# A change to a kernel

A Trainium2 kernel in raw Bass. Each change is traced through the code before it is run; then its result is given, and at the end why.

## The inputs

From the reference program:

~~~python
kernel_name = 'mk_seq_postln_d1_jaxref_r8_6734e9'
~~~

The reference program's inputs, by name, type and shape:

~~~text
L0_attn_x: float32 [8, 256, 128]
L0_attn_Wq: float32 [128, 128]
L0_attn_bq: float32 [128]
L0_attn_Wk: float32 [128, 8]
L0_attn_bk: float32 [8]
L0_attn_Wv: float32 [128, 8]
L0_attn_bv: float32 [8]
L0_attn_Wo: float32 [128, 128]
L0_attn_bo: float32 [128]
L0_ffn_g1: float32 [128]
L0_ffn_g2: float32 [128]
L0_ffn_wq: float32 [128, 1024]
L0_ffn_wk: float32 [128, 256]
L0_ffn_wv: float32 [128, 256]
L0_ffn_wo: float32 [1024, 128]
L0_ffn_router_w: float32 [128, 8]
L0_ffn_router_b: float32 [8]
L0_ffn_w1: float32 [8, 128, 256]
L0_ffn_w2: float32 [8, 128, 256]
L0_ffn_w3: float32 [8, 256, 128]
~~~

## The kernel

This version passes the check below. Parts that the changes do not touch are left out, as marked.

~~~python
from contextlib import ExitStack
import numpy as np
import concourse.bass as bass
from concourse import mybir
F32 = mybir.dt.float32
F32R = mybir.dt.float32r
BF16 = mybir.dt.bfloat16
ALU = mybir.AluOpType
ACT = mybir.ActivationFunctionType
AX = mybir.AxisListType
P = 128
NB, T, C = 8, 256, 128
NT = T // P
NTILES = NB * NT
H = 16
DA = C // H
DB = 64
HKV = 4
G = H // HKV
E, HID = 8, 256
CAP = NB * T // E
EPS_LN, EPS_RMS = 1e-5, 1e-6
NEG = -1e30
NG = 512
QA = DA * (H + 1)
QB = (H + HKV) * DB
DIAG0, OFF, DIAG1 = 0, 1, 2
BLOCKS = {DIAG0: (0, 0), OFF: (0, 1), DIAG1: (1, 1)}
CHUNKS = [(DIAG0, 0), (DIAG0, 1), (OFF, 0), (DIAG1, 0), (OFF, 1), (DIAG1, 1)]
NCH = len(CHUNKS)
PM_A = [("P", "xT")] + [("M", f"m{i}") for i in range(6)] + [("P", "qkv")] \
    + [("M", f"m{i}") for i in range(6, 12)] + [("M", "nmT"), ("P", "qT"), ("P", "kT0"), ("P", "kT1")]
ST_A = [("S", "pv0"), ("T", "wo0"), ("T", "wo1"), ("S", "pv1")]
PM_B = [("M", f"m{i}") for i in range(4)] + [("P", "xT"), ("M", "m4"), ("M", "m5"), ("M", "m6"), ("M", "m7")] \
# ... lines 35 to 37 left out
ST_B = [("S", f"pv{i}") for i in range(6)] + [("T", "wo0"), ("T", "wo1"), ("S", "pv6"), ("S", "pv7"),
                                              ("T", "xfT"), ("T", "lg")]
AHEAD = {"P": 2, "M": 1, "S": 0, "T": -1}
FULL = 1
class Ring:
    def __init__(self, order, before=0):
        assert len(order) % 2 == 0
        self.order, self.before = order, before
    def active(self, step):
        return [use for stage, use in self.order if 0 <= step + AHEAD[stage] < NB]
    def index(self, step, use):
        at = step if isinstance(step, int) else FULL
        ahead = self.before + sum(len(self.active(i)) for i in range(-2, at))
        return ahead + self.active(at).index(use), 0 if isinstance(step, int) else step - FULL
    def bank(self, step, use):
        return self.index(step, use)[0] % 2
    def full(self, step, use):
        fixed, more = self.index(step, use)
        return more * len(self.order) + (fixed + 1)
    def freed(self, step, use):
        fixed, more = self.index(step, use)
        return more * (len(self.order) // 2) + fixed // 2
    def total(self):
        return self.before + NB * len(self.order)
RING_PM_A, RING_ST_A = Ring(PM_A), Ring(ST_A)
RING_PM_B, RING_ST_B = Ring(PM_B, RING_PM_A.total()), Ring(ST_B, RING_ST_A.total())
def consts():
    pos = np.arange(T, dtype=np.float32).reshape(NT, P)
    def freq(d, n):
        return (np.float32(1.0) / np.float32(10000.0) ** (np.arange(0, d, 2, dtype=np.float32) / np.float32(d)))
# ... lines 68 to 78 left out
    iota = np.tile(np.arange(E, dtype=np.float32), (P, 1))
# ... lines 80 to 86 left out
ROT = NT * DA * 2 + NT * DB * 2
CF_ID, CF_ROT, CF_IOTA, CF_DOWN, CF_ONES = 0, P, P + ROT, P + ROT + E, P + ROT + 2 * E
CF = CF_ONES + P
CB_ID, CB_ADD, CB_QMASK, CB_KMASK, CB_ONES, CB_TRI = (P * i for i in range(6))
CB = 6 * P
WB_IN = 16 * 8
CHAIN_A, CHAIN_B = 2 * NT + 4, 2 + 4
R96 = 3 * 4 * DA
HK = HID // P
GT = NG // P
NGROUPS = NB * T // NG
CHAIN_F = 2 * GT + 3 + 3 * 4
W_IN = 16 * 9
def build(nc, x, Wq, bq, Wk, bk, Wv, bv, Wo, bo, g1, g2, wq, wk, wv, wo, router_w, router_b,
          w1, w2, w3, cf, cb, out):
    with ExitStack() as ctx:
        inv_dram = nc.dram_tensor("inv_dram", (2 * H, P), F32, kind="Internal").ap()
        def sb(name, shape, dt=F32):
            return ctx.enter_context(nc.sbuf_tensor(name, shape, dt))
        def psum(name, shape):
            return ctx.enter_context(nc.psum_tensor(name, shape, F32))
        def sem(name):
            return ctx.enter_context(nc.semaphore(name))
        ps_st = psum("ps_st", [P, 2, 2, 512])
# ... lines 111 to 141 left out
        xf_all = x_all
        xfT_all = sb("xfT_all", [P, NTILES * P])
        lg_all = sb("lg_all", [P, NTILES, E])
        xs = [sb(f"xs{u}", [P, NT, C]) for u in range(2)]
        xT = [sb(f"xT{u}", [P, T]) for u in range(2)]
        qbuf = [sb(f"qbuf{u}", [P, H * T], F32R) for u in range(2)]
        q96 = [b[0:R96, 0:4 * T].rearrange("p (b t) -> p b t", b=4) for b in qbuf]
        qhi = [b[:, 0:H // 2 * T].rearrange("p (j t) -> p j t", j=H // 2) for b in qbuf]
        qlo = [b[:, H // 2 * T:].rearrange("p (j t) -> p j t", j=H // 2) for b in qbuf]
        kbuf = [sb(f"kbuf{u}", [P, 4 * T + HKV // 2 * T], F32R) for u in range(2)]
        k96 = [b[0:R96, 0:4 * T].rearrange("p (a t) -> p a t", a=4) for b in kbuf]
        kdiag = [b[:, 0:4 * T].rearrange("p (j b t) -> p j b t", j=HKV // 2, b=2) for b in kbuf]
        klo = [b[:, 4 * T:].rearrange("p (j t) -> p j t", j=HKV // 2) for b in kbuf]
        pt = sb("pt", [P, 3, H, P])
        nrow = sb("nrow", [P, H, T], BF16)
        negmax = sb("negmax", [2 * H, P], BF16)
        rmax = sb("rmax", [P, NT * H])
        qkr = sb("qkr", [P, NT, QB + HKV * DB])
        prod = sb("prod", [P, 2, 512])
        qh = sb("qh", [P, T], F32R)
        ql = sb("ql", [P, T], F32R)
        khr = sb("khr", [P, NT, DA], F32R)
        kz = sb("kz", [P, NT, 4 * (R96 + DA)])
        va = [sb(f"va{u}", [P, NT, 4, 2, 4 * DA]) for u in range(2)]
        vb = [sb(f"vb{u}", [P, NT, HKV, 2 * DB]) for u in range(2)]
        pvb = [sb(f"pvb{u}", [P, 2, NT, HKV // 2, 512]) for u in range(2)]
        flat0, flat1 = (b[:, :, :, :, :].rearrange("p a b c d -> p (a b c d)") for b in pvb)
        pvs = flat0[0:8 * DA, 0:NT * 512].rearrange("p (t c) -> p t c", t=NT)
        ora, ords = flat0[:, 1024:1024 + T], flat0[:, 1280:1280 + T]
        w1s, w2s = (flat0[:, E * HID * i:E * HID * (i + 1)].rearrange("p (e n) -> p e n", e=E) for i in range(2))
        w3s = flat1[:, 0:E * HID // P * C].rearrange("p (e k c) -> p e k c", e=E, k=HID // P)
        sums = sb("sums", [2 * H, P])
        oT = sb("oT", [P, NT, HKV // 2, G, P])
        y = sb("y", [P, NT, C])
        stat = sb("stat", [P, NT, 6])
        mv = sb("mv", [P, NT, 2])
        junk = sb("junk", [P, NT, C])
        xn = sb("xn", [P, NT, C])
        xf = sb("xf", [P, NT, C])
        xfT = sb("xfT", [P, T])
        class Root:
            def __init__(self, name):
                self.ss, self.v, self.ln, self.r0, self.a, self.r = (
                    sb(f"{name}_{x}", [P, NT]) for x in ("ss", "v", "ln", "r0", "a", "r"))
        root_p, root_t = Root("root_p"), Root("root_t")
        top = sb("top", [P, 2, NTILES])
        oh = sb("oh", [P, 2, NTILES, E])
        oh_b = sb("oh_b", [P, 2, NTILES, E], BF16)
        rt = sb("rt", [P, 2, NTILES, E])
        ru = sb("ru", [P, 4, NTILES])
# ... lines 192 to 203 left out
        fmv = sb("fmv", [P, GT, 2])
        froot = sb("froot", [P, 3, GT])
        oh_in, e_in, cnt_in, chain_r = sem("oh_in"), sem("e_in"), sem("cnt_in"), sem("chain_r")
        up_full = sem("up_full")
        a_in = sem("a_in")
        prod_e = sem("prod_e")
        hid_in = sem("hid_in")
        down_full = sem("down_full")
        acc0_in, acc_in = sem("acc0_in"), sem("acc_in")
        chain_f, fin_in = sem("chain_f"), sem("fin_in")
        inv_sb = sem("inv_sb")
        oTa = oT[:, 0, 0, 0:2, :].rearrange("p g c -> p (g c)")
        def groups(eng, body):
            body(0)
            with eng.Fori(1, NGROUPS) as j:
                body(j)
        w_in = sem("w_in")
        wb_in = sem("wb_in")
        wc_in = sem("wc_in")
        wo_in = sem("wo_in")
        x0_in, x_in = sem("x0_in"), sem("x_in")
        prep = sem("prep")
        zeroed = sem("zeroed")
        pm_full, st_full = sem("pm_full"), sem("st_full")
        pm_free = [sem("pm_free0"), sem("pm_free1")]
        st_free = [sem("st_free0"), sem("st_free1")]
        sc_full = sem("sc_full")
        probs = sem("probs")
        xs_in = sem("xs_in")
        xn_in = sem("xn_in")
        prod_in = sem("prod_in")
        rot_in = sem("rot_in")
        add_in = sem("add_in")
        v_in = sem("v_in")
        hi_in = sem("hi_in")
        kz_in = sem("kz_in")
        chain_k = sem("chain_k")
# ... lines 241 to 254 left out
        xf_in = sem("xf_in")
        xfa_in = sem("xfa_in")
        out_dma = sem("out_dma")
        def tiles(ap, n):
            return ap[:, bass.ds(n * NT, NT), :]
        def emptied(eng, ring, step, use):
            free = pm_free if ring in (RING_PM_A, RING_PM_B) else st_free
            eng.wait_ge(free[ring.bank(step, use)], ring.freed(step, use) + 1)
        def some(value):
            return not isinstance(value, int) or value > 0
        def pipeline(eng, step):
            def one(s, u):
                step(s, u, {x for x, a in AHEAD.items() if not isinstance(s, int) or 0 <= s + a < NB})
            for s in range(-2, FULL):
                one(s, s % 2)
            with eng.Fori(0, (NB - 2 - FULL) // 2) as j:
                one(2 * j + FULL, FULL % 2)
                one(2 * j + (FULL + 1), 1 - FULL % 2)
            for s in range(FULL + 2 * ((NB - 2 - FULL) // 2), NB + 1):
                one(s, s % 2)
        block = ctx.enter_context(nc.Block())
        @block.sync
        def _(sp):
            nc.sync.dma_start(cft[:, :], cf).then_inc(w_in, 16)
            nc.sync.dma_start(wa_raw[:, 0:C], Wq).then_inc(w_in, 16)
            nc.sync.dma_start(wa_raw[:, C:C + DA], Wk).then_inc(w_in, 16)
            nc.sync.dma_start(wa_raw[:, C + DA:], Wv).then_inc(w_in, 16)
            nc.sync.dma_start(cbt[:, :], cb).then_inc(w_in, 16)
            for i, b in enumerate((bq, bk, bv)):
                lo = [0, C, C + DA][i]
                nc.sync.dma_start(ba_raw[:, lo:lo + b.shape[0]], b[None, :]).then_inc(w_in, 16)
            nc.sync.dma_start(boa[:, :], bo[None, :]).then_inc(w_in, 16)
            def row_of_max(ring, s):
                emptied(sp, ring, s, "nmT")
                for t in range(NT):
                    nc.sync.dma_start(nrow[0:1, :, P * t:P * (t + 1)],
                                      negmax[H * t:H * (t + 1), :]).then_inc(n_dma, 16)
            def step_a(s, u, on):
# ... lines 293 to 300 left out
                if "P" in on:
                    emptied(sp, RING_PM_A, s, "qT")
                    for i, part in enumerate((qh, qh, ql)):
                        nc.sync.dma_start(q96[u][4 * DA * i:4 * DA * (i + 1), :, :].bitcast(F32),
                                          part[:, :].bitcast(F32)).then_inc(q_dma, 16)
            for q in range(4):
                rows = 4 * DA
                nc.sync.dma_start(woa[rows * q:rows * (q + 1), :],
                                  Wo[rows * q:rows * (q + 1), :].rearrange("(h d) c -> d h c", d=DA)) \
                    .then_inc(wo_in, 16)
            pipeline(sp, step_a)
            def step_b(s, u, on):
                if "T" in on:
                    sp.wait_ge(inv_sb, s)
                    nc.sync.dma_start(inv_dram, sums[:, :]).then_inc(i_dma, 16)
                    sp.wait_ge(i_dma, 16 * s)
                    for b in range(2):
                        nc.sync.dma_start(oT[DB * b:DB * (b + 1)].rearrange("p t k g c -> p (t k g c)"),
                                          inv_dram[H * b:H * (b + 1), :].rearrange("(o h) c -> o (h c)", o=1)
                                          .broadcast_to([DB, H * P])) \
                            .then_inc(b_dma, 16)
                if "M" in on:
                    row_of_max(RING_PM_B, s)
                if "S" in on:
                    emptied(sp, RING_ST_B, s, "pv7")
                    for b in range(2):
                        lone = DB * (1 - b)
                        nc.sync.dma_start(sums[H * b:H * (b + 1), :],
                                          pvb[u][lone:lone + 1, b].rearrange("o t j c -> o (t j c)")) \
                            .then_inc(s_dma, 16)
            pipeline(sp, step_b)
            sp.wait_ge(oT_in, NB + NB - 1)
            nc.sync.dma_start(w1s, w1.rearrange("e c h -> c e h")).then_inc(wc_in, 16)
            nc.sync.dma_start(w2s, w2.rearrange("e c h -> c e h")).then_inc(wc_in, 16)
            sp.wait_ge(oT_in, NB + NB)
            nc.sync.dma_start(w3s, w3.rearrange("e (k p) c -> p e k c", p=P)).then_inc(wc_in, 16)
            def store(j):
                sp.wait_ge(fin_in, j + 1)
                nc.sync.dma_start(out.rearrange("b (t p) c -> p (b t) c", p=P)[:, bass.ds(j * GT, GT), :],
                                  yout[:, :, :]).then_inc(out_dma, 16)
            groups(sp, store)
            sp.wait_ge(out_dma, 16 * NGROUPS)
        @block.gpsimd
        def _(pool):
            nc.gpsimd.memset(kz[:, :, :], 0.0).then_inc(zeroed, 1)
            for u in range(2):
                nc.gpsimd.memset(va[u][:, :, :, :, :], 0.0).then_inc(zeroed, 1)
            pool.wait_ge(zeroed, 3)
            for u in range(2):
                for q in range(4):
                    nc.gpsimd.memset(va[u][:, :, q, 1, DA * q:DA * (q + 1)], 1.0)
                nc.gpsimd.memset(vb[u][:, :, :, :], 1.0).then_inc(prep, 1)
            pool.wait_ge(w_in, W_IN)
            nc.gpsimd.tensor_copy(nrow[:, :, :].rearrange("p h (t c) -> p (h t) c", t=NT),
                                  kmask.unsqueeze(1).broadcast_to([P, H * NT, P])).then_inc(prep, 1)
            def step_a(s, u, on):
                if "P" in on:
                    n = s + 2
                    if some(n - 1):
                        pool.wait_ge(rot_in, n - 1)
                    pool.wait_ge(*(x0_in, 16) if isinstance(n, int) and n == 0 else (x_in, 16))
                    nc.gpsimd.tensor_copy(xs[u][:, :, :], tiles(x_all, n)).then_inc(xs_in, 1)
            pipeline(pool, step_a)
            def step_b(s, u, on):
                n, m = s + 2, s - 1
                if "P" in on:
                    if some(n - 1):
                        pool.wait_ge(xn_in, n - 1)
                    nc.gpsimd.tensor_copy(xs[u][:, :, :], tiles(x1_all, n)).then_inc(xs_in, 1)
                if "T" in on:
                    pool.wait_ge(b_dma, 32 * s)
                    for b in range(2):
                        if "P" in on:
                            pool.wait_ge(xs_in, NB + n + 1)
                        else:
                            pool.wait_ge(v_in, NB)
                            pool.wait_ge(xfa_in, m)
                        for t in range(NT):
                            half = slice(DB * b, DB * (b + 1))
                            ins = nc.gpsimd.tensor_tensor(
                                oT[half, t], pvb[1 - u][half, b, t, :, :].rearrange("p k (g c) -> p k g c", g=G),
                                oT[half, t], ALU.mult)
                    ins.then_inc(oT_in, 1)
                    pool.wait_ge(oT_in, NB + s)
                def add_rotary(t):
                    for i in range(3):
                        emptied(pool, RING_PM_B, s, f"qkv{t}{i}")
                        w = 512 if i < 2 else HKV * DB
                        part = qkr[:, t, 512 * i:512 * i + w]
                        nc.gpsimd.tensor_tensor(part, part, prod[:, (3 * t + i) % 2, 0:w], ALU.add) \
                            .then_inc(add_in, 1)
                if "P" in on:
                    add_rotary(0)
                    add_rotary(1)
                if "P" in on:
                    pool.wait_ge(pm_full, RING_PM_B.full(s, "qkT00"))
                if "T" in on:
                    pool.wait_ge(xf_in, m + 1)
                    nc.gpsimd.tensor_copy(tiles(xf_all, m), xf[:, :, :])
                    emptied(pool, RING_ST_B, s, "xfT")
                    nc.gpsimd.tensor_copy(xfT_all[:, bass.ds(m * T, T)], xfT[:, :]).then_inc(xfa_in, 1)
                if "P" in on:
                    for b in range(2):
                        for t in range(NT):
                            v = qkr[:, t, QB:].rearrange("p (k b d) -> p k b d", b=2, d=DB)[:, :, b, :]
                            ins = nc.gpsimd.tensor_copy(vb[u][:, t, b::2, DB * b:DB * (b + 1)], v)
                    ins.then_inc(v_in, 1)
            pool.wait_ge(x1_in, NB)
            for u in range(2):
                nc.gpsimd.memset(kdiag[u][:, :, :, :].bitcast(F32), 0.0).then_inc(zeroed, 1)
            pipeline(pool, step_b)
        @block.tensor
        def _(pe):
            def pm(ring, s, use):
                b, f = ring.bank(s, use), ring.freed(s, use)
                if some(f):
                    pe.wait_ge(pm_free[b], f)
                return ps_pm[:, b, :]
            def st(ring, s, use):
                b, f = ring.bank(s, use), ring.freed(s, use)
                if some(f):
                    pe.wait_ge(st_free[b], f)
                return ps_o[:, b, :]
            def mask_rows(ring, s, i):
                o = pm(ring, s, f"m{i}")
                heads = 4 if i < 4 else 2
                o = o.rearrange("p (h k) -> p h k", h=heads)
                nc.tensor.matmul(o[:, :, P * (i >= 4):], ident_b, qmask.unsqueeze(1).broadcast_to([P, heads, P]),
                                 start=True, stop=False, skip_group_check=True)
                return o
            def max_rows(ring, s):
                o = pm(ring, s, "nmT")
                emptied(pe, ring, s, "m11")
                nc.tensor.transpose(o[0:NT * H, 0:P], rmax[:, :], ident).then_inc(pm_full, 1)
            def key_scores(count, c, products):
                kind, half = CHUNKS[c]
# ... lines 437 to 440 left out
                for b in range(2):
                    o = ps_st[:, c % 2, b, :].rearrange("p (h t) -> p h t", h=4)
                    hs = slice(8 * half + 4 * b, 8 * half + 4 * b + 4)
                    for i, (k, q) in enumerate(products(hs, kt, qt)):
                        nc.tensor.matmul(o, k, q, start=i == 0, stop=False)
                    row = nrow[:, hs, P * qt:P * (qt + 1)]
                    if kind == OFF:
                        mm = nc.tensor.matmul(o, ones_b, row[0:1], start=False, stop=True)
                    else:
                        mm = nc.tensor.matmul(o, add_row, row, start=False, stop=True)
                mm.then_inc(sc_full, 1)
            def turn_x(ring, s, src):
                o = pm(ring, s, "xT")
                for t in range(NT):
                    mm = nc.tensor.transpose(o[:, P * t:P * (t + 1)], src[:, t, :], ident)
                mm.then_inc(pm_full, 1)
            pe.wait_ge(prep, 5)
            pe.wait_ge(w_in, W_IN)
            def step_a(s, u, on):
                n = s + 2
                def project_out():
                    if "T" in on:
                        for t in range(NT):
                            o = st(RING_ST_A, s, f"wo{t}")
                            if t == 0:
                                pe.wait_ge(oT_in, s)
                            pe.wait_ge(wo_in, 64)
                            nc.tensor.matmul(o[:, 0:C], oTa[:, P * t:P * (t + 1)], woa[:, :],
                                             start=True, stop=False)
                            nc.tensor.matmul(o[:, 0:C], ones_f[0:1], boa[:, :],
                                             start=False, stop=True).then_inc(st_full, 1)
                def scores(c):
                    if "S" in on:
                        key_scores(s, c, lambda hs, kt, qt: [(k96[u][:, hs.start // 4, P * kt:P * (kt + 1)],
                                                              q96[u][:, :, P * qt:P * (qt + 1)])])
                def values(qt):
                    if "S" in on:
                        o = st(RING_ST_A, s, f"pv{qt}")[0:8 * DA, :].rearrange("p (h t) -> p h t", h=4)
                        pe.wait_ge(probs, s * NCH + (2 if qt == 0 else NCH))
                        blocks = [(DIAG0, 0)] if qt == 0 else [(OFF, 0), (DIAG1, 1)]
                        for i, (kind, kt) in enumerate(blocks):
                            for q in range(4):
                                mm = nc.tensor.matmul(o, va[u][:, kt, q, :, :].rearrange("p k c -> p (k c)"),
                                                      pt[:, kind, 4 * q:4 * q + 4, :], start=i + q == 0,
                                                      stop=i == len(blocks) - 1 and q == 3)
                        mm.then_inc(st_full, 1)
                def project():
                    if "P" in on:
                        o = pm(RING_PM_A, s, "qkv")
                        emptied(pe, RING_PM_A, s, "xT")
                        k = QA + DA
                        for t in range(NT):
                            nc.tensor.matmul(o[:, k * t:k * (t + 1)], xT[u][:, P * t:P * (t + 1)], wa[:, :],
                                             start=True, stop=False)
                            mm = nc.tensor.matmul(o[:, k * t:k * (t + 1)], ones_f[0:1], ba[:, :],
                                                  start=False, stop=True)
                        mm.then_inc(pm_full, 1)
                def turn_qk():
                    if "P" in on:
                        o = pm(RING_PM_A, s, "qT")
                        pe.wait_ge(rot_in, n + 1)
                        for t in range(NT):
                            mm = nc.tensor.transpose(o[:, P * t:P * (t + 1)], qkr[:, t, 0:C], ident)
                        mm.then_inc(pm_full, 1)
                        pe.wait_ge(kz_in, n + 1)
                        for i in range(2):
                            o = pm(RING_PM_A, s, f"kT{i}")
                            for h in range(2):
                                for t in range(NT):
                                    lo = R96 * (2 * i + h)
                                    mm = nc.tensor.transpose(o[0:R96, T * h + P * t:T * h + P * (t + 1)],
                                                             kz[:, t, lo:lo + R96], ident)
                            mm.then_inc(pm_full, 1)
                def maxima(lo, hi):
                    if "M" in on:
                        if lo == 0:
                            pe.wait_ge(q_dma, 48 * (s + 2))
                            if "P" not in on:
                                emptied(pe, RING_PM_A, s - 1, "kT1")
                        for i in range(lo, hi):
                            o = mask_rows(RING_PM_A, s, i)
                            q, k = (q96[1 - u][:, i, 0:P], k96[1 - u][:, :, 0:P]) if i < 4 else \
                                (q96[1 - u][:, (i - 4) // 2, P:], k96[1 - u][:, 2 * (i % 2):2 * (i % 2) + 2, :])
                            nc.tensor.matmul(o, q, k, start=False, stop=True, skip_group_check=True) \
                                .then_inc(pm_full, 1)
# ... lines 526 to 550 left out
            def step_b(s, u, on):
                n = s + 2
                def scores(c):
                    def products(hs, kt, qt):
                        hk = hs.start // G
                        half, pair = slice(DB * (hk % 2), DB * (hk % 2 + 1)), hk // 2
                        kk, qq = slice(P * kt, P * (kt + 1)), slice(P * qt, P * (qt + 1))
                        kh, kl = kdiag[u][half, pair, hk % 2, kk], klo[u][half, pair, kk]
                        qh, ql = qhi[u][half, pair::2, qq], qlo[u][half, pair::2, qq]
                        return [(kh, qh), (kl, qh), (kh, ql)]
                    if "S" in on:
                        key_scores(s + NB, c, products)
                def maxima(lo, hi):
                    if "M" in on:
                        for i in range(lo, hi):
# ... lines 566 to 571 left out
                            else:
                                mm = nc.tensor.matmul(o, qhi[1 - u][:, i - 4, P:], kdiag[1 - u][:, i % 2, :, :],
                                                      start=False, stop=True, skip_group_check=True)
                            mm.then_inc(pm_full, 1)
                def values(lo, hi):
                    for i in range(lo, hi) if "S" in on else ():
                        qt, hk = i // HKV, i % HKV
                        o = st(RING_ST_B, s, f"pv{i}")
                        pe.wait_ge(probs, (s + NB) * NCH + (1, 2, 4, NCH)[2 * qt + hk // 2])
                        blocks = [(DIAG0, 0)] if qt == 0 else [(OFF, 0), (DIAG1, 1)]
                        for j, (kind, kt) in enumerate(blocks):
                            mm = nc.tensor.matmul(o.rearrange("p (h t) -> p h t", h=G), vb[u][:, kt, hk, :],
                                                  pt[:, kind, G * hk:G * (hk + 1), :], start=j == 0,
                                                  stop=j == len(blocks) - 1)
                        mm.then_inc(st_full, 1)
                def project(t):
                    if "P" in on:
                        if t == 0:
                            emptied(pe, RING_PM_B, s, "xT")
                        for i in range(3):
                            o = pm(RING_PM_B, s, f"qkv{t}{i}")
                            nc.tensor.matmul(o, xT[u][:, P * t:P * (t + 1)], wqkv[:, 512 * i:512 * (i + 1)],
                                             start=True, stop=True).then_inc(pm_full, 1)
                def turn_qk(t):
                    for i in range(3) if "P" in on else ():
                        o = pm(RING_PM_B, s, f"qkT{t}{i}")
                        pe.wait_ge(add_in, 6 * n + (3 * t + i + 1))
                        for j in range(4 if i < 2 else 2):
                            mm = nc.tensor.transpose(o[:, P * j:P * (j + 1)],
                                                     qkr[:, t, 512 * i + P * j:512 * i + P * (j + 1)], ident)
                        mm.then_inc(pm_full, 1)
                def project_out():
                    for t in range(NT) if "T" in on else ():
                        o = st(RING_ST_B, s, f"wo{t}")
                        if t == 0:
                            pe.wait_ge(oT_in, NB + s)
                        for j in range(H // 2):
                            mm = nc.tensor.matmul(o[:, 0:C], oT[:, t, j % 2, j // 2, :], wob[:, j, :],
                                                  start=j == 0, stop=j == H // 2 - 1)
                        mm.then_inc(st_full, 1)
                if "S" in on:
                    pe.wait_ge(n_dma, 32 * (NB + s + 1))
# ... lines 614 to 639 left out
                if "T" in on:
                    o = st(RING_ST_B, s, "xfT")
                    pe.wait_ge(xf_in, s)
                    for t in range(NT):
                        mm = nc.tensor.transpose(o[:, P * t:P * (t + 1)], xf[:, t, :], ident)
                    mm.then_inc(st_full, 1)
                turn_qk(0)
                if "T" in on:
                    o = st(RING_ST_B, s, "lg")
                    emptied(pe, RING_ST_B, s, "xfT")
                    for t in range(NT):
                        nc.tensor.matmul(o[:, E * t:E * (t + 1)], xfT[:, P * t:P * (t + 1)], rw[:, :],
                                         start=True, stop=False)
                        mm = nc.tensor.matmul(o[:, E * t:E * (t + 1)], ones_f[0:1], rb[:, :],
                                              start=False, stop=True)
                    mm.then_inc(st_full, 1)
                turn_qk(1)
            pe.wait_ge(wb_in, WB_IN)
            pipeline(pe, step_b)
            def counts():
                pe.wait_ge(oh_in, 1)
                o = ps_o[:, 0, 0:2 * NTILES * E].rearrange("p (k t e) -> p k t e", k=2, t=NTILES)
                nc.tensor.matmul(o, tri, oh_b[:, :, :, :], start=True, stop=False, skip_group_check=True)
                for i in range(NTILES - 1):
                    mm = nc.tensor.matmul(o[:, :, i + 1:, :], cbt[:, CB_ONES:CB_ONES + P],
                                          oh_b[:, :, i, :].unsqueeze(2).broadcast_to([P, 2, NTILES - 1 - i, E]),
                                          start=False, stop=i == NTILES - 2, skip_group_check=True)
                mm.then_inc(cnt_in, 1)
            def group(j):
                xg = xfT_all[:, bass.ds(j * NG, NG)]
                def up(e):
                    for k in range(HK):
                        i = HK * e + k
                        need = j * (E * HK) + (i - 1)
                        if some(need):
                            pe.wait_ge(prod_e, need)
                        nc.tensor.matmul(ps_st[:, i % 2, 0, :], w1s[:, e, P * k:P * (k + 1)], xg, start=True, stop=True)
                        nc.tensor.matmul(ps_st[:, i % 2, 1, :], w2s[:, e, P * k:P * (k + 1)], xg,
                                         start=True, stop=True).then_inc(up_full, 1)
                def down(e):
                    pe.wait_ge(hid_in, j * (E * HK) + HK * (e + 1))
                    need = j * E + (e - 1)
                    if some(need):
                        pe.wait_ge(acc_in, need)
                    for t in range(GT):
                        for k in range(HK):
                            mm = nc.tensor.matmul(ps_pm[:, e % 2, C * t:C * (t + 1)], hid[:, e % 2, k, P * t:P * (t + 1)],
                                                  w3s[:, e, k, :], start=k == 0, stop=k == HK - 1)
                    mm.then_inc(down_full, 1)
                up(0)
                for e in range(E):
                    if e + 1 < E:
                        up(e + 1)
                    down(e)
            pe.wait_ge(xfa_in, NB)
            counts()
            pe.wait_ge(wc_in, 48)
            groups(pe, group)
        @block.vector
        def _(dve):
            def newton(root, chain, at):
                nc.vector.tensor_tensor(root.a[:, :], root.r0[:, :], root.r0[:, :], ALU.mult).then_inc(chain, 1)
                dve.wait_ge(chain, at + 1)
                nc.vector.tensor_tensor(root.a[:, :], root.a[:, :], root.v[:, :], ALU.mult).then_inc(chain, 1)
                dve.wait_ge(chain, at + 2)
                nc.vector.tensor_scalar(root.a[:, :], root.a[:, :], -0.5, 1.5, ALU.mult, ALU.add).then_inc(chain, 1)
                dve.wait_ge(chain, at + 3)
                nc.vector.tensor_tensor(root.r[:, :], root.r0[:, :], root.a[:, :], ALU.mult).then_inc(chain, 1)
                dve.wait_ge(chain, at + 4)
            def mean_square(src, root, chain, at, var):
                for t in range(NT):
                    nc.vector.tensor_tensor_reduce(junk[:, t, :], src[:, t, :], src[:, t, :], 1.0, 0.0, ALU.mult,
                                                   ALU.add, root.ss[:, t:t + 1]).then_inc(chain, 1)
                dve.wait_ge(chain, at + 2)
                nc.vector.tensor_scalar(root.v[:, :], root.ss[:, :], 1.0 / C, EPS_RMS, ALU.mult, ALU.add) \
                    .then_inc(var, 1)
# ... lines 716 to 720 left out
            def reduce_rows(ring, s, lo, hi, heads_of):
                for i in range(lo, hi):
                    b = ring.bank(s, f"m{i}")
                    dve.wait_ge(pm_full, ring.full(s, f"m{i}"))
                    nc.vector.tensor_reduce(heads_of(i), ps_pm[:, b, :].rearrange("p (h k) -> p h k", h=4 if i < 4 else 2),
                                            AX.X, ALU.max).then_inc(pm_free[b], 1)
            def step_a(s, u, on):
                n, m = s + 2, s - 1
                def heads(i):
                    r = rmax.rearrange("p (t a b) -> p t a b", t=NT, a=4)
                    return r[:, 0, :, i] if i < 4 else r[:, 1, 2 * (i % 2):2 * (i % 2) + 2, (i - 4) // 2]
                def maxima(lo, hi):
                    if "M" in on:
                        reduce_rows(RING_PM_A, s, lo, hi, heads)
# ... lines 735 to 744 left out
                            def cols(ap, at):
                                return ap[:, t, 0:C].rearrange("p (a d b) -> p a d b", a=4, d=DA)[:, :, at:at + hi - lo, :]
# ... lines 747 to 766 left out
                def split():
                    if "P" not in on:
                        return
                    b = RING_PM_A.bank(s, "qT")
                    dve.wait_ge(hi_in, n + 1)
                    for q in range(4):
                        nc.vector.tensor_copy(va[u][:, :, q, 0, DA * q:DA * (q + 1)], qkr[:, :, QA:QA + DA])
                    nc.vector.tensor_tensor(ql[:, :], ps_pm[:, b, 0:T], qh[:, :].bitcast(F32), ALU.subtract) \
                        .then_inc(pm_free[b], 1)
                def normalise():
                    if "T" not in on:
                        return
                    dve.wait_ge(o_dma, 64 * s)
                    nc.vector.reciprocal(ords[:, :], ords[:, :]).then_inc(inv_in, 1)
                    dve.wait_ge(inv_in, s)
                    nc.vector.tensor_tensor(oTa, ora[:, :], ords[:, :], ALU.mult).then_inc(oT_in, 1)
# ... lines 783 to 801 left out
                def layernorm():
                    if "T" not in on:
                        return
                    dve.wait_ge(r0_t, m + 1)
                    newton(root_t, chain_t, CHAIN_A * m + 2 * NT)
                    for t in range(NT):
                        ins = nc.vector.tensor_scalar(tiles(x1_all, m)[:, t, :], y[:, t, :], mv[:, t, 0:1],
                                                      root_t.r[:, t:t + 1], ALU.subtract, ALU.mult)
                    ins.then_inc(x1_in, 1)
# ... lines 811 to 820 left out
            def step_b(s, u, on):
                n, m = s + 2, s - 1
                def heads(i):
                    r = rmax.rearrange("p (t k g) -> p t k g", t=NT, k=HKV)
                    return r[:, 0, :, i] if i < 4 else r[:, 1, 2 * (i % 2):2 * (i % 2) + 2, (i - 4) // 2]
                def maxima(lo, hi):
                    if "M" in on:
                        reduce_rows(RING_PM_B, s, lo, hi, heads)
# ... lines 829 to 837 left out
                        def heads(ap, lo, hi):
                            return ap.rearrange("p (h d) -> p h d", h=nh)[:, :, lo:hi]
                        def tab(k, lo, hi):
                            return rot_b[:, k, t, lo:hi].unsqueeze(1).broadcast_to([P, nh, hi - lo])
# ... lines 842 to 894 left out
                if "T" in on:
                    dve.wait_ge(r0_t, NB + m + 1)
                    newton(root_t, chain_t, CHAIN_A * NB + CHAIN_B * m + 2)
                    if some(m):
                        dve.wait_ge(xfa_in, m)
                    for t in range(NT):
                        ins = nc.vector.scalar_tensor_tensor(xf[:, t, :], y[:, t, :], root_t.r[:, t:t + 1],
# ... lines 902 to 912 left out
            def route():
                at = [0]
                def link(ins):
                    at[0] += 1
                    ins.then_inc(chain_r, 1)
                    dve.wait_ge(chain_r, at[0])
                def per_expert(ap):
                    return ap.unsqueeze(2).broadcast_to([P, NTILES, E])
                def per_tile(ap):
                    return ap.unsqueeze(1).broadcast_to([P, NTILES, E])
                TT, V = nc.vector.tensor_tensor, nc.vector
# ... lines 924 to 936 left out
                link(V.tensor_copy(oh_b[:, :, :, :], oh[:, :, :, :]))
                V.tensor_tensor(ru[:, 1], top[:, 1, :], top[:, 0, :], ALU.subtract).then_inc(oh_in, 1)
                dve.wait_ge(e_in, 1)
                link(V.tensor_scalar(ru[:, 3], ru[:, 2], 1.0, None, ALU.add))
                link(V.reciprocal(score[:, 0], ru[:, 3]))
                link(TT(score[:, 1], ru[:, 2], score[:, 0], ALU.mult))
                dve.wait_ge(cnt_in, 1)
                cnt = ps_o[:, 0, 0:2 * NTILES * E].rearrange("p (k t e) -> p k t e", k=2, t=NTILES)
                link(V.tensor_copy(rt[:, 0], cnt[:, 0]))
                link(TT(rt[:, 1], rt[:, 0], cnt[:, 1], ALU.add))
                for k in range(2):
                    link(V.scalar_tensor_tensor(oh[:, k], rt[:, k], float(CAP), oh[:, k], ALU.is_lt, ALU.mult))
                    link(V.tensor_reduce(fits[:, k], oh[:, k], AX.X, ALU.add))
                    link(TT(rt[:, k], oh[:, k], per_tile(iota), ALU.mult))
                    link(V.tensor_reduce(ru[:, k], rt[:, k], AX.X, ALU.max))
                link(TT(ru[:, 0], ru[:, 0], ru[:, 1], ALU.max))
                link(TT(fits[:, :], fits[:, :], score[:, :], ALU.mult))
                link(TT(score[:, :], score[:, :], fits[:, :], ALU.subtract))
                link(TT(wx[:, :], score[:, 0], score[:, 1], ALU.add))
                link(TT(ru[:, 1], fits[:, 0], fits[:, 1], ALU.add))
                link(TT(rt[:, 0], per_tile(iota), per_expert(ru[:, 0]), ALU.is_equal))
                link(TT(we[:, :, :], rt[:, 0], per_expert(ru[:, 1]), ALU.mult))
            def group(j):
                gt = bass.ds(j * GT, GT)
                if some(j):
                    dve.wait_ge(fin_in, j)
                for t in range(GT):
                    nc.vector.scalar_tensor_tensor(acc[:, t, :], xf_all[:, gt, :][:, t, :], wx[:, gt][:, t:t + 1],
                                                   z_all[:, gt, :][:, t, :], ALU.mult, ALU.add).then_inc(acc0_in, 1)
                nc.vector.tensor_copy(weg[:, :, :], we[:, gt, :]).then_inc(acc0_in, 1)
                dve.wait_ge(acc0_in, (GT + 1) * (j + 1))
                def gate(e):
                    for k in range(HK):
                        i = HK * e + k
                        dve.wait_ge(a_in, j * (E * HK) + (i + 1))
                        nc.vector.tensor_tensor(gated[:, i % 2, :], asb[:, i % 2, :], ps_st[:, i % 2, 1, :],
                                                ALU.mult).then_inc(prod_e, 1)
                def add(e):
                    dve.wait_ge(down_full, j * E + (e + 1))
                    if e:
                        dve.wait_ge(acc_in, j * E + e)
                    for t in range(GT):
                        ins = nc.vector.scalar_tensor_tensor(acc[:, t, :], ps_pm[:, e % 2, C * t:C * (t + 1)],
                                                             weg[:, t, e:e + 1], acc[:, t, :], ALU.mult, ALU.add)
                    ins.then_inc(acc_in, 1)
# ... lines 982 to 989 left out
                def link(ins, n=1):
                    k[0] += n
                    ins.then_inc(chain_f, 1)
                    if n == 1:
                        dve.wait_ge(chain_f, c0 + k[0])
                V, TT = nc.vector, nc.vector.tensor_tensor
# ... lines 996 to 1020 left out
            route()
            dve.wait_ge(xfa_in, NB)
            groups(dve, group)
        @block.scalar
        def _(act):
# ... lines 1026 to 1034 left out
            def exp_chunk(count, c, scale):
                kind, half = CHUNKS[c]
                act.wait_ge(sc_full, count * NCH + (c + 1))
                nc.scalar.activation(pt[:, kind, 8 * half:8 * half + 8, :],
                                     ps_st[:, c % 2, :, :].rearrange("p b (h t) -> p (b h) t", h=4),
                                     ACT.Exp, scale=scale).then_inc(probs, 1)
            def neg_max(ring, s, count):
                b = ring.bank(s, "nmT")
                act.wait_ge(pm_full, ring.full(s, "nmT"))
                if some(count):
                    act.wait_ge(n_dma, 32 * count)
                nc.scalar.activation(negmax[:, :], ps_pm[0:NT * H, b, 0:P], ACT.Copy, scale=-1.0) \
                    .then_inc(pm_free[b], 1)
            def turned_x(ring, s, u):
                b = ring.bank(s, "xT")
                act.wait_ge(pm_full, ring.full(s, "xT"))
                nc.scalar.activation(xT[u][:, :], ps_pm[:, b, 0:T], ACT.Copy).then_inc(pm_free[b], 1)
            def inverse_root(root, var, ln, r0, count):
                act.wait_ge(var, count)
                nc.scalar.activation(root.ln[:, :], root.v[:, :], ACT.Ln).then_inc(ln, 1)
                act.wait_ge(ln, count)
                nc.scalar.activation(root.r0[:, :], root.ln[:, :], ACT.Exp, scale=-0.5).then_inc(r0, 1)
            def step_a(s, u, on):
                n, m = s + 2, s - 1
                def high_parts():
                    if "P" in on:
                        b = RING_PM_A.bank(s, "qT")
                        act.wait_ge(pm_full, RING_PM_A.full(s, "qT"))
                        if some(n):
                            act.wait_ge(q_dma, 48 * n)
                        nc.scalar.activation(qh[:, :], ps_pm[:, b, 0:T], ACT.Copy).then_inc(hi_in, 1)
                        for i in range(2):
                            b = RING_PM_A.bank(s, f"kT{i}")
                            act.wait_ge(pm_full, RING_PM_A.full(s, f"kT{i}"))
                            nc.scalar.activation(k96[u][:, 2 * i:2 * i + 2, :],
                                                 ps_pm[0:R96, b, :].rearrange("p (a t) -> p a t", a=2),
                                                 ACT.Copy).then_inc(pm_free[b], 1)
                def take_values(qt):
                    if "S" in on:
                        b = RING_ST_A.bank(s, f"pv{qt}")
                        act.wait_ge(st_full, RING_ST_A.full(s, f"pv{qt}"))
                        if qt == 0 and "T" in on:
                            act.wait_ge(o_dma, 64 * s)
                        nc.scalar.activation(pvs[:, qt, :], ps_o[0:8 * DA, b, :], ACT.Copy).then_inc(st_free[b], 1)
                def exp(c):
                    if "S" in on:
                        exp_chunk(s, c, DA ** -0.5)
# ... lines 1082 to 1097 left out
            def step_b(s, u, on):
                n, m = s + 2, s - 1
                def exp(c):
                    if "S" in on:
                        exp_chunk(s + NB, c, DB ** -0.5)
                def take_values(lo, hi):
                    for i in range(lo, hi) if "S" in on else ():
                        b = RING_ST_B.bank(s, f"pv{i}")
                        act.wait_ge(st_full, RING_ST_B.full(s, f"pv{i}"))
                        if i == 0 and some(s - 1):
                            act.wait_ge(oT_in, NB + s - 1)
                        qt, hk = i // HKV, i % HKV
                        nc.scalar.activation(pvb[u][:, hk % 2, qt, hk // 2, :], ps_o[:, b, :], ACT.Copy) \
                            .then_inc(st_free[b], 1)
                def high_parts(t):
                    for i in range(3) if "P" in on else ():
                        b = RING_PM_B.bank(s, f"qkT{t}{i}")
                        act.wait_ge(pm_full, RING_PM_B.full(s, f"qkT{t}{i}"))
                        src = ps_pm[:, b, :].rearrange("p (j t) -> p j t", j=4)
                        cols = slice(P * t, P * (t + 1))
                        if i < 2:
                            ins = nc.scalar.activation(qhi[u][:, 4 * i:4 * i + 4, cols], src, ACT.Copy)
                        else:
                            for k in range(2):
                                half = slice(DB * k, DB * (k + 1))
                                ins = nc.scalar.activation(kdiag[u][half, :, k, cols], src[half, 0:2], ACT.Copy)
                        ins.then_inc(hi_in, 1)
                exp(0)
# ... lines 1126 to 1135 left out
                exp(4)
                if "T" in on:
                    inverse_root(root_t, var_t, ln_t, r0_t, NB + m + 1)
                exp(5)
                if "M" in on:
                    neg_max(RING_PM_B, s, NB + s + 1)
                take_values(6, 8)
                if "T" in on:
                    b = RING_ST_B.bank(s, "xfT")
                    act.wait_ge(st_full, RING_ST_B.full(s, "xfT"))
                    if some(m):
                        act.wait_ge(xfa_in, m)
                    nc.scalar.activation(xfT[:, :], ps_o[:, b, 0:T], ACT.Copy).then_inc(st_free[b], 1)
                high_parts(0)
                high_parts(1)
            act.wait_ge(zeroed, 5)
            pipeline(act, step_b)
            def group(j):
                def copy(i):
                    act.wait_ge(up_full, j * (E * HK) + (i + 1))
                    need = j * (E * HK) + (i - 1)
                    if some(need):
                        act.wait_ge(prod_e, need)
                    nc.scalar.activation(asb[:, i % 2, :], ps_st[:, i % 2, 0, :], ACT.Copy).then_inc(a_in, 1)
                def gelu(i):
                    act.wait_ge(prod_e, j * (E * HK) + (i + 1))
                    need = j * E + (i // HK - 1)
                    if i % HK == 0 and some(need):
                        act.wait_ge(down_full, need)
                    nc.scalar.activation(hid[:, i // HK % 2, i % HK, :], gated[:, i % 2, :], ACT.Gelu).then_inc(hid_in, 1)
                copy(0)
                for i in range(E * HK):
                    if i + 1 < E * HK:
                        copy(i + 1)
                    gelu(i)
            act.wait_ge(oh_in, 1)
            nc.scalar.activation(ru[:, 2], ru[:, 1], ACT.Exp).then_inc(e_in, 1)
            nc.scalar.preload_act_table_set("gelu_and_others")
            groups(act, group)
_NAMES = ["L0_attn_x", "L0_attn_Wq", "L0_attn_bq", "L0_attn_Wk", "L0_attn_bk", "L0_attn_Wv", "L0_attn_bv",
          "L0_attn_Wo", "L0_attn_bo", "L0_ffn_g1", "L0_ffn_g2", "L0_ffn_wq", "L0_ffn_wk", "L0_ffn_wv",
          "L0_ffn_wo", "L0_ffn_router_w", "L0_ffn_router_b", "L0_ffn_w1", "L0_ffn_w2", "L0_ffn_w3"]
def kernel(**inputs):
    import concourse.bacc as bacc
    from concourse.bass_utils import run_bass_kernel_spmd
    nc = bacc.Bacc("TRN2", target_bir_lowering=False, num_devices=1)
    arrays, args = {}, []
    cf, cb = consts()
    for name, a in [(n, inputs[n]) for n in _NAMES] + [("table_f32", cf), ("table_bf16", cb)]:
        a = np.ascontiguousarray(a)
        arrays[f"in_{name}"] = a
        args.append(nc.dram_tensor(f"in_{name}", a.shape, mybir.dt.from_np(a.dtype), kind="ExternalInput").ap())
    args.append(nc.dram_tensor("out_0", (NB, T, C), F32, kind="ExternalOutput").ap())
    build(nc, *args)
# ... lines 1190 to 1192 left out
~~~

## The check

Each version is built for the chip and then run in the instruction-level simulator with its race detector on. The run must end, and the outputs must be finite and agree with the reference within bounds. A version can fail by a data race, a semaphore race, a deadlock, NaN or inf, wrong values, a read of memory that it has not written, or a refusal by the build. The simulator fills memory that was never written with NaN and refuses most reads of bytes that still belong to an earlier tile.

## Change 1, to the kernel above

~~~diff
--- before.py
+++ after.py
@@ -170,6 +170,10 @@
         ora, ords = flat0[:, 1024:1024 + T], flat0[:, 1280:1280 + T]
         w1s, w2s = (flat0[:, E * HID * i:E * HID * (i + 1)].rearrange("p (e n) -> p e n", e=E) for i in range(2))
         w3s = flat1[:, 0:E * HID // P * C].rearrange("p (e k c) -> p e k c", e=E, k=HID // P)
+        w12h, w12l = (b[:, 0:2 * E * HID].rearrange("p (w e n) -> p w e n", w=2, e=E) for b in qbuf)
+        xgh, xgl = (b[:, 0:NG] for b in kbuf)
+        wh_in, wl_in = sem("wh_in"), sem("wl_in")
+        xgh_in, xgl_in = sem("xgh_in"), sem("xgl_in")
         sums = sb("sums", [2 * H, P])
         oT = sb("oT", [P, NT, HKV // 2, G, P])
         y = sb("y", [P, NT, C])
@@ -409,6 +413,11 @@
             for u in range(2):
                 nc.gpsimd.memset(kdiag[u][:, :, :, :].bitcast(F32), 0.0).then_inc(zeroed, 1)
             pipeline(pool, step_b)
+            for e in range(0, E, 2):
+                for w in range(2):
+                    pool.wait_ge(wh_in, e + (w + 1))
+                    nc.gpsimd.tensor_tensor(w12l[:, w, e:e + 2, :], (w1s, w2s)[w][:, e:e + 2, :],
+                                            w12h[:, w, e:e + 2, :].bitcast(F32), ALU.subtract).then_inc(wl_in, 1)
         @block.tensor
         def _(pe):
             def pm(ring, s, use):
@@ -666,16 +675,20 @@
                                           start=False, stop=i == NTILES - 2, skip_group_check=True)
                 mm.then_inc(cnt_in, 1)
             def group(j):
-                xg = xfT_all[:, bass.ds(j * NG, NG)]
+                pe.wait_ge(xgl_in, j + 1)
                 def up(e):
                     for k in range(HK):
                         i = HK * e + k
                         need = j * (E * HK) + (i - 1)
                         if some(need):
                             pe.wait_ge(prod_e, need)
-                        nc.tensor.matmul(ps_st[:, i % 2, 0, :], w1s[:, e, P * k:P * (k + 1)], xg, start=True, stop=True)
-                        nc.tensor.matmul(ps_st[:, i % 2, 1, :], w2s[:, e, P * k:P * (k + 1)], xg,
-                                         start=True, stop=True).then_inc(up_full, 1)
+                        for w in range(2):
+                            pe.wait_ge(wl_in, 2 * (e // 2) + (w + 1))
+                            wh, wl = w12h[:, w, e, P * k:P * (k + 1)], w12l[:, w, e, P * k:P * (k + 1)]
+                            nc.tensor.matmul(ps_st[:, i % 2, w, :], wh, xgh, start=True, stop=False)
+                            nc.tensor.matmul(ps_st[:, i % 2, w, :], wh, xgl, start=False, stop=False)
+                            mm = nc.tensor.matmul(ps_st[:, i % 2, w, :], wl, xgh, start=False, stop=True)
+                        mm.then_inc(up_full, 1)
                 def down(e):
                     pe.wait_ge(hid_in, j * (E * HK) + HK * (e + 1))
                     need = j * E + (e - 1)
@@ -958,6 +971,9 @@
                 link(TT(we[:, :, :], rt[:, 0], per_expert(ru[:, 1]), ALU.mult))
             def group(j):
                 gt = bass.ds(j * GT, GT)
+                dve.wait_ge(xgh_in, j + 1)
+                nc.vector.tensor_tensor(xgl, xfT_all[:, bass.ds(j * NG, NG)], xgh.bitcast(F32), ALU.subtract) \
+                    .then_inc(xgl_in, 1)
                 if some(j):
                     dve.wait_ge(fin_in, j)
                 for t in range(GT):
@@ -1151,6 +1167,7 @@
             act.wait_ge(zeroed, 5)
             pipeline(act, step_b)
             def group(j):
+                nc.scalar.activation(xgh, xfT_all[:, bass.ds(j * NG, NG)], ACT.Copy).then_inc(xgh_in, 1)
                 def copy(i):
                     act.wait_ge(up_full, j * (E * HK) + (i + 1))
                     need = j * (E * HK) + (i - 1)
@@ -1168,6 +1185,12 @@
                     if i + 1 < E * HK:
                         copy(i + 1)
                     gelu(i)
+            act.wait_ge(wc_in, 32)
+            for e in range(0, E, 2):
+                for w in range(2):
+                    nc.scalar.activation(w12h[:, w, e:e + 2, :], (w1s, w2s)[w][:, e:e + 2, :], ACT.Copy) \
+                        .then_inc(wh_in, 1)
+            act.wait_ge(xfa_in, NB)
             act.wait_ge(oh_in, 1)
             nc.scalar.activation(ru[:, 2], ru[:, 1], ACT.Exp).then_inc(e_in, 1)
             nc.scalar.preload_act_table_set("gelu_and_others")
~~~

### Trace

1. The hunks, in order.
 - Names: `w12h`/`w12l` view columns 0:4096 of `qbuf[0]`/`qbuf[1]`; `xgh`/`xgl` view columns 0:512 of `kbuf[0]`/`kbuf[1]`. Four semaphores are added: `wh_in`, `wl_in`, `xgh_in`, `xgl_in`.
 - gpsimd: after `pipeline(pool, step_b)`, eight subtractions write `w12l`, waiting on `wh_in` and raising `wl_in`.
 - tensor: `group` waits on `xgl_in`; each up product becomes three matmuls on the split operands, with a wait on `wl_in`.
 - vector: `group` first writes `xgl`.
 - scalar: `group` first writes `xgh`.
 - scalar, before the routing exponential: `act.wait_ge(wc_in, 32)`, eight copies into `w12h`, then `act.wait_ge(xfa_in, NB)`.

2. Shapes. `qbuf` has H*T = 4096 columns and 2*E*HID = 4096, so the view is exact. `kbuf` has 4*256 + 2*256 = 1536 columns and NG = 512 fits. No SBUF tensor is added. One slice `w12h[:, w, e:e+2, :]` is [128, 2, 256], equal to `w1s[:, e:e+2, :]`. Shapes agree.

3. Can the copies into `w12h` overwrite queries still being read? `qbuf[0]` is read by scores at s = 6 (u = 0), and `qbuf[1]` by scores at s = 7. The scalar engine waits for `sc_full` in every `exp_chunk`, including the last chunk at s = 7, before these copies. The increment is on the last matmul of the chunk, and the Trainium skill (TensorE) says matmuls complete in program order. Both buffers have therefore been read. `w12l` on gpsimd follows through `wh_in`, which is raised after those scalar waits. That question closes.

4. Counts of the weight split. Gpsimd waits `e + (w + 1)`: 1, 2 for e = 0; 3, 4 for e = 2; 7, 8 for e = 6. The scalar engine raises `wh_in` in the same order, eight times. PE waits `2 * (e // 2) + (w + 1)`: for e = 0 and 1 it needs 1 then 2; for e = 7 it needs 7 then 8. Both `wh` and `wl` are written by then. The waits repeat in later groups and are already satisfied.

5. Who makes `w1s` and `w2s` available to the scalar engine? The sync queue has these lines:
 `sp.wait_ge(oT_in, NB + NB - 1)`
 `nc.sync.dma_start(w1s, ...).then_inc(wc_in, 16)`
 `nc.sync.dma_start(w2s, ...).then_inc(wc_in, 16)`
 `sp.wait_ge(oT_in, NB + NB)`
 `nc.sync.dma_start(w3s, ...).then_inc(wc_in, 16)`
 Three transfers share `wc_in`, with a final total of 48. The new wait asks for 32. Does 32 mean that the first two have landed?

6. Test of that question. The third transfer is issued once `oT_in` reaches 16. That value comes from the gpsimd multiplication of the last T step, s = 8. It needs `b_dma` and the x1/xf bookkeeping, none of which depends on `wc_in`. No wait on `wc_in` stands on the sync queue between the second and third transfers. So all three can be in flight together.
 The sums that reach 32 are then several: w1 + w2, w1 + w3, w2 + w3, or partial counts of all three. The Trainium skill (DMA) states that completion is not FIFO per issuing engine, that data descriptors of one queue may finish out of order, and that a threshold shared by two in-flight DMAs can be passed by the later one's early increments.
 The old consumer, `pe.wait_ge(wc_in, 48)`, asked for the full total, where no ambiguity exists. The threshold 32 is new.

7. Does anything else order the scalar read after w2? Before the wait, the scalar queue runs `pipeline(act, step_b)`, whose waits concern `st_full`, `xfa_in`, `var_t` and the like. None is raised by the weight transfers. Could the scalar wait itself precede the issue of w3? It would have to gate `oT_in` 16, and it does not: the scalar engine's work for the last T step after that multiplication is downstream of it, and the wait on 32 blocks nothing on sync before the third transfer. The increment of w3 is therefore unordered with the wait, and the reads of `w2s` (or `w1s`) have no sure producer. The finding stands: a wait that different increments can meet.

8. The remaining places: `xgh`. Written in group 0 after `act.wait_ge(xfa_in, NB)`, so `xfT_all` is complete. In group j+1 it is rewritten after the scalar engine's last `gelu`, which waited `prod_e` for (j+1)*16. Each `prod_e` follows `a_in`, which follows `up_full`, so PE's reads of group j have ended. The vector subtraction reading `xgh` precedes its own gates, so `prod_e` covers it as well.

9. `xgl`. The vector engine rewrites it in group j+1 after waiting `xgh_in` at j+2, which the scalar engine raises only after all products of group j. PE's first read waits `xgl_in` at j+1, and through that also sees `xgh`. The counts rise by one per group, including the Fori groups 1 to 3. Old readers of `kbuf` end with the last scores, already covered by `sc_full`.

10. PSUM and legality. Each `ps_st[:, i % 2, w, :]` is one 512-column bank; the first of three matmuls has `start=True`, the last `stop=True`. `up_full` is raised by the final one, after w = 1. Reuse still waits `prod_e`. The gpsimd subtraction uses SBUF only. `ql` is already an F32R difference on the vector engine; whether the builder treats a gpsimd F32R output differently, the Trainium skill does not say. Deadlock: the scalar engine waits for w1 and w2, whose issue needs `oT_in` 15 and the end of the sync queue's own pipeline; gpsimd reaches `wh_in` after its pipeline; no cycle appears.

11. Weighing. The buffers, counts and bank reuse hold. The one fault is `act.wait_ge(wc_in, 32)`: three unordered transfers feed that semaphore, and the third may supply part of the 32. It is reachable on the printed lines, and a detector that examines which increments may meet a wait should report it before the unordered read of `w2s`. The remaining doubt is whether same-queue transfers are treated as ordered there. The forecast is a semaphore race.

Verdict before the run: it fails with a semaphore race (chance of passing: 17 in 100).

### Result

The version failed with a semaphore race.

~~~text
SemaphoreRace: Activation (I-6311) waits for semaphore $120 wc_in >= 32, which can be met by SP (I-268) (incremented it to 16), SP (I-269) (incremented it to 32) and also by SP (I-269) (incremented it to 32), SP (I-271) (incremented it to 48): on hardware the wait may pass after either.
~~~

## Trying a fix

Steps 5 and 6 found it. I-6311 is `act.wait_ge(wc_in, 32)`; I-268, I-269 and I-271 are the loads of `w1s`, `w2s` and `w3s`, taking `wc_in` to 16, 32 and 48. A separate semaphore for `w3s` leaves exactly 32 for the first two.

~~~diff
--- before.py
+++ after.py
@@ -225,4 +225,5 @@
         wb_in = sem("wb_in")
         wc_in = sem("wc_in")
+        w3_in = sem("w3_in")
         wo_in = sem("wo_in")
         x0_in, x_in = sem("x0_in"), sem("x_in")
@@ -338,5 +339,5 @@
             nc.sync.dma_start(w2s, w2.rearrange("e c h -> c e h")).then_inc(wc_in, 16)
             sp.wait_ge(oT_in, NB + NB)
-            nc.sync.dma_start(w3s, w3.rearrange("e (k p) c -> p e k c", p=P)).then_inc(wc_in, 16)
+            nc.sync.dma_start(w3s, w3.rearrange("e (k p) c -> p e k c", p=P)).then_inc(w3_in, 16)
             def store(j):
                 sp.wait_ge(fin_in, j + 1)
@@ -707,5 +708,5 @@
             pe.wait_ge(xfa_in, NB)
             counts()
-            pe.wait_ge(wc_in, 48)
+            pe.wait_ge(w3_in, 16)
             groups(pe, group)
         @block.vector
~~~

`wc_in` now totals 32, so the scalar wait needs both full loads. PE reads only `w3s` directly and waits for its whole 16; `wl_in` carries the split weights to it. No new wait can form a cycle, and one semaphore is added. The main risk is a hidden fault in the unrun split products: numerical bounds, or a detector complaint about the reused `qbuf` and `kbuf`. The recounted orders make a pass likely. Chance of passing: 85 in 100.

The patched version passed the check.

The pass confirms that the reported race is gone: `act.wait_ge(wc_in, 32)` now asks for the whole total of two loads. It does not show that the values hold on hardware, since the patched version was not run on a chip. The patch cures the fault and keeps the early split. PE's direct wait on the `w1s` and `w2s` loads goes, and `wl_in` covers it. The check refuses no other wait.

## Why change 1 failed

An uncounted increment is safe when it is ordered after the wait, or after the increments that the wait counted. The third load's was ordered after neither. By the Trainium skill's DMA page, an intermediate count on a semaphore shared by transfers in flight does not tell which bytes landed. Before the change, `pe.wait_ge(wc_in, 48)` asked for the full total.

A chip could be harmed too: the copies into `w12h` could read old `pvb` data.

The trace in hindsight. Steps 5 and 6 decided it, and step 7 rightly added that nothing on the printed scalar lines orders the third increment after the wait. The recounts hold: `wh_in` and `wl_in` reach 8, there are 4 groups, and `prod_e` rises by 16 per group. The result settles the doubt of step 11: the check does not treat these same-queue loads' increments of `wc_in` as ordered. The doubt in step 10 about a gpsimd F32R output is settled by the patched version, which keeps that subtraction, builds and passes. Steps 6 and 7 pass over left-out lines, among them 1126 to 1135 of the scalar engine. In the patched version `wc_in` ends at 32 and the run ends, so no left-out line waits on it for more.

To carry over. When a change adds a wait below the final count of a semaphore, or a new increment to a semaphore that is waited on, find each increment that the wait does not count. It is safe when it is ordered after the wait, or after the increments that the wait counts. Issuing a DMA later on the same queue orders its increment after neither.
